# A change to a kernel

A Trainium2 kernel in raw Bass. Each change is traced through the code before it is run; then its result is given, and at the end why.

## The inputs

From the reference program:

~~~python
kernel_name = 'mk_early_fusion_d2_tok_img768_r4_3024fa'
~~~

The reference program's inputs, by name, type and shape:

~~~text
x: float32 [16, 3, 128, 128]
txt: float32 [16, 32, 192]
L0_tok_ln_weight: float32 [3840]
L0_tok_ln_bias: float32 [3840]
L0_tok_proj_weight: float32 [192, 3840]
L0_tok_proj_bias: float32 [192]
L0_attn_W_reduce: float32 [192, 96]
L0_attn_b_reduce: float32 [96]
L0_attn_W_qkv: float32 [96, 288]
L0_attn_b_qkv: float32 [288]
L0_attn_W_proj: float32 [96, 192]
L0_attn_b_proj: float32 [192]
L0_ffn_w_router: float32 [192, 8]
L0_ffn_wi: float32 [8, 192, 768]
L0_ffn_wo: float32 [8, 768, 192]
L1_attn_w_qkv: float32 [576, 192]
L1_attn_w_proj: float32 [192, 192]
L1_attn_b_proj: float32 [192]
L1_ffn_slot_params: float32 [192, 8, 4]
L1_ffn_scale: float32 []
L1_ffn_W_down: float32 [8, 192, 24]
L1_ffn_b_down: float32 [8, 24]
L1_ffn_W_up: float32 [8, 24, 192]
L1_ffn_b_up: float32 [8, 192]
~~~

## The kernel

This version passes the check below. Parts that the changes do not touch are left out, as marked.

~~~python
from contextlib import ExitStack
import concourse.bass as bass
from concourse import mybir
ALU = mybir.AluOpType
ACT = mybir.ActivationFunctionType
F32 = mybir.dt.float32
AX_X = mybir.AxisListType.X
B, C, IMG, PATCH = 16, 3, 128, 16
SIDE = IMG // PATCH
IMG_TOK = SIDE * SIDE
TXT_TOK = 32
N = IMG_TOK + TXT_TOK
D = 192
HD = D // 2
PAIRS = B // 2
PATCH_DIM = PATCH * PATCH * 5 * C
K_IN = C * PATCH * PATCH
K_HALO = C * 4 * PATCH
KT_IN = K_IN // 128
KT = KT_IN + 2
HALO2 = K_HALO - 128
W_TILES = 5 * KT_IN + 1
C1, HEADS0, HDIM0, SEGS = 96, 12, 8, 4
SEG = N // SEGS
GRP = 4
NGRP = HEADS0 // GRP
PADSEG = 32
SCALE0 = float(HDIM0) ** -0.5
E, F = 8, 768
S = 2 * N
CAP = int(2 * 1.25 * S / E)
PADCAP = 64
FT = F // 128
SLOTS = PAIRS * CAP
NS, PS_, HS = 8, 4, 24
NP = NS * PS_
LN_EPS = 1e-5
L1_EPS = 1e-12
L2_EPS = 1e-6
TINY = 1e-18
CONSTS = [("ident", 128), ("ones", 128), ("tri", 96), ("l1mask", 96), ("iota", CAP), ("vmask", 32),
# ... lines 42 to 46 left out
CONST_W = _at
def build(nc, xin, xhalo, txt, wtok, wtok2, lnw, lnb, tokbias, consts, wred, bred, wqkv0, bqkv0, wproj0, bproj0,
          wrouter, wi, wo, wq1, wkv1, wproj1, bproj1, slots, lscale, wdown, bdown, wup, bup, out):
    with ExitStack() as ctx:
        def sb(name, shape, dt=F32):
            return ctx.enter_context(nc.sbuf_tensor("sb_" + name, shape, dt))
        sems = {}
        def sem(name):
            if name not in sems:
                sems[name] = ctx.enter_context(nc.semaphore(name))
            return sems[name]
        PS = ctx.enter_context(nc.psum_tensor("banks", [128, 8, 512], F32))
        cst = sb("cst", [128, CONST_W])
        def const(name, rows=128):
            a, w = CONST_AT[name]
            return cst[0:rows, a:a + w]
# ... lines 63 to 73 left out
        w_eff = shared2[:, 2 * nx:2 * nx + KT * (D + 1)].rearrange("k (t n) -> k t n", t=KT)
# ... lines 75 to 107 left out
        logits_all = sb("logits", [N, B + 4, E])
        logits = logits_all[:, 4:]
        r_top = sb("r_top", [N, 6, B])
        r_e = sb("r_e", [N, 6, B, E])
        slot_of = sb("slot_of", [N, B, E])
        gate_of = sb("gate_of", [N, B, E])
# ... lines 114 to 116 left out
        comb = shared3[:, 0:4 * E * PADCAP].rearrange("t (q p e c) -> t q p e c", q=2, p=2, e=E)
# ... lines 118 to 156 left out
        def stand(eng):
            eng.sem_inc(sem("carried_" + ("ve" if eng is nc.vector else "pe")), 1)
        def flip(dst, src):
            rows = src.shape[0]
            return nc.tensor.transpose(dst, src, ident[0:rows, 0:rows])
        block = ctx.enter_context(nc.Block())
        @block.sync
        def _(sp):
            sp.dma_start(cst[:], consts).then_inc(sem("cst_in"), 16)
            sp.dma_start(ln_w[:], lnw).then_inc(sem("lnwb_in"), 16)
            sp.dma_start(ln_b[:], lnb).then_inc(sem("lnwb_in"), 16)
            sp.dma_start(tok_bias[:], tokbias.partition_broadcast(128)).then_inc(sem("tokbias_in"), 16)
            for c in range(3):
                a, b = c * 10, (c + 1) * 10 + (c == 2)
                sp.dma_start(w_tok[:, a:b], wtok[:, a:b]).then_inc(sem(f"wtok_in{c}"), 16)
            sp.dma_start(w_tok2[:], wtok2).then_inc(sem("wtok2_in"), 16)
            sp.dma_start(h[IMG_TOK:N], txt.rearrange("b t d -> t b d")).then_inc(sem("txt_in"), 16)
            for q in range(2):
                sp.dma_start(x_k[:, q, 0:KT - 1], xin[q]).then_inc(sem(f"x_in{q}"), 16)
                sp.dma_start(x_k[0:HALO2, q, KT - 1], xhalo[q]).then_inc(sem(f"x_in{q}"), 16)
            with sp.Fori(1, PAIRS // 2) as i:
                for q in range(2):
                    sp.wait_ge(sem("tok_ps"), i * 2 + (q - 1))
                    sp.dma_start(x_k[:, q, 0:KT - 1], xin[bass.ds(i * 2 + q, 1)]).then_inc(sem(f"x_in{q}"), 16)
                    sp.dma_start(x_k[0:HALO2, q, KT - 1], xhalo[bass.ds(i * 2 + q, 1)]).then_inc(sem(f"x_in{q}"), 16)
            n = 0
            for dst, src in [(w_red[:], wred), (b_red[:], bred), (w_qkv0[:], wqkv0), (b_qkv0[:], bqkv0),
                             (w_proj0[:], wproj0), (b_proj0[:], bproj0.partition_broadcast(N)),
                             (w_router[:], wrouter)]:
                sp.dma_start(dst, src).then_inc(sem("attn0_in"), 16)
            for dst, src in [(w_q1[:], wq1), (w_kv1[:], wkv1), (w_proj1[:], wproj1),
                             (b_proj1[:], bproj1.partition_broadcast(N)), (slot_raw[:], slots),
                             (l_scale[:], lscale.partition_broadcast(HD)), (w_down[:], wdown), (b_down[:], bdown),
                             (w_up[:], wup), (b_up[:], bup)]:
                sp.dma_start(dst, src).then_inc(sem("layer1_in"), 16)
            with sp.Fori(0, E // 2) as i:
                for q in range(2):
                    sp.wait_ge(sem("eo_ps"), i * 4 + 2 * q + 2)
                    sp.dma_start(wi_sl[:, q], wi[bass.ds(i * 2 + q, 1)]).then_inc(sem(f"wexp_in{q}"), 16)
                    sp.dma_start(wo_sl[:, q], wo[bass.ds(i * 2 + q, 1)]).then_inc(sem(f"wexp_in{q}"), 16)
            out_v = out.rearrange("b t d -> t b d")
            for b in range(0, B, 4):
                sp.wait_ge(sem("y_added"), b + 4)
                sp.dma_start(out_v[:, b:b + 4], h[:, b:b + 4]).then_inc(sem("stored"), 16)
            sp.wait_ge(sem("stored"), 16 * (B // 4))
        @block.gpsimd
        def _(gp):
            gp.memset(qT[:], 0.0).then_inc(sem("pads_zero"), 1)
            gp.memset(h_all[:, 0:4], 0.0).then_inc(sem("pads_zero"), 1)
            gp.memset(h_all[:, B + 4:B + 8], 0.0).then_inc(sem("pads_zero"), 1)
            gp.wait_ge(sem("w_eff"), KT)
            gp.wait_ge(sem("bias_row_ps"), 1)
            gp.memset(shared[:], 0.0).then_inc(sem("pads_zero"), 1)
            gp.wait_ge(sem("cst_in"), 16)
            gp.tensor_copy(w_eff[:, :, D], const("mult")).then_inc(sem("mult_ready"), 1)
            gp.wait_ge(sem("attn0_in"), 16 * 7)
            def keep_normalized(i):
                gp.wait_ge(sem("r_xn"), i * 4 + 4)
                gp.tensor_copy(xn2_all[:, bass.ds(i * 4, 4), :], xnr[:]).then_inc(sem("r_kept"), 1)
            with gp.Fori(0, B // 4) as i:
                gp.wait_ge(sem("a_xn"), i * 4 + 4)
                for p in range(4):
                    hp = h_all[:, bass.ds(i * 4 + (4 + p), 1), :]
                    gp.tensor_tensor(hp, hp, b_proj0[:].unsqueeze(1), ALU.add).then_inc(sem("h_biased"), 1)
                keep_normalized(i)
            keep_normalized(B // 4)
            with gp.Fori(0, PAIRS // 2) as i:
                for q in range(2):
                    gp.wait_ge(sem("disp_ps"), i * 4 + 2 * q + 2)
                    if q == 0:
                        gp.wait_ge(sem("r_kept"), B // 4 + 1)
                    gp.tensor_copy(x_disp[:, q], xn2[:, bass.ds(i * 4 + 2 * q, 2), :]).then_inc(sem("xdisp"), 1)
            gp.wait_ge(sem("layer1_in"), 16 * 10)
            gp.wait_ge(sem("xeT"), 2 * PAIRS + 4)
            gp.memset(shared3[:], 0.0).then_inc(sem("pads_zero"), 1)
            with gp.Fori(0, B // 4) as i:
                gp.wait_ge(sem("b_xn"), i * 4 + 4)
                for p in range(4):
                    hp = h[:, bass.ds(i * 4 + p, 1), :]
                    gp.tensor_tensor(hp, hp, b_proj1[:].unsqueeze(1), ALU.add).then_inc(sem("h_biased"), 1)
        @block.tensor
        def _(pe):
# ... lines 239 to 242 left out
            for t in range(W_TILES):
                if t % 10 == 0 and t < 30:
                    pe.wait_ge(sem(f"wtok_in{t // 10}"), 16)
                nc.tensor.matmul(PS[:, 0, 0:D], ln_b[:, t:t + 1].to_broadcast([128, 128]), w_tok[:, t],
                                 start=(t == 0), stop=False)
            pe.wait_ge(sem("wtok2_in"), 16)
            nc.tensor.matmul(PS[:, 0, 0:D], ln_b[0:HALO2, W_TILES:W_TILES + 1].to_broadcast([HALO2, 128]), w_tok2[:],
                             start=False, stop=True).then_inc(sem("bias_row_ps"), 1)
            pe.wait_ge(sem("w_eff"), KT)
            for t in range(KT):
                rows = 128 if t < KT - 1 else HALO2
                mm = nc.tensor.matmul(PS[:, 1, 0:D], ones[0:rows], w_eff[0:rows, t, 0:D], start=(t == 0), stop=(t == KT - 1))
            mm.then_inc(sem("col_sum_ps"), 1)
            pe.wait_ge(sem("mult_ready"), 1)
            with pe.Fori(0, PAIRS // 2) as i:
                for q in range(2):
                    pe.wait_ge(sem(f"x_in{q}"), i * 32 + 32)
                    pe.wait_ge(sem("tok_mid"), i * 2 + q + 1)
                    for t in range(KT):
                        rows = 128 if t < KT - 1 else HALO2
                        nc.tensor.matmul(PS[:, 2 + q, 0:D + 1], x_k[0:rows, q, t], w_eff[0:rows, t],
                                         start=(t == 0), stop=(t == KT - 1))
                    pe.wait_ge(sem("x_sq"), i * 2 + q + 1)
                    for t in range(KT):
                        rows = 128 if t < KT - 1 else HALO2
                        mm = nc.tensor.matmul(PS[:, 2 + q, 200:201], x_sq[0:rows, q, t], const("mult")[0:rows, t:t + 1],
                                              start=(t == 0), stop=(t == KT - 1))
                    mm.then_inc(sem("tok_ps"), 1)
            pe.wait_ge(sem("attn0_in"), 16 * 7)
            pe.wait_ge(sem("pads_zero"), 4)
            def route_products(i):
                for q in range(2):
                    pe.wait_ge(sem("r_xn"), i * 4 + 2 * q + 2)
                    if not isinstance(i, int):
                        pe.wait_ge(sem("a_vexp"), i * 4 + 2 * q + 2)
                    for p in range(2):
                        for kh in range(2):
                            mm = flip(PS[0:HD, 4 * q + 3, (kh * 2 + p) * N:(kh * 2 + p + 1) * N],
                                      xnr[:, 2 * q + p, kh * HD:(kh + 1) * HD])
                    mm.then_inc(sem("r_xnT_ps"), 1)
                for q in range(2):
                    pe.wait_ge(sem("r_xnT"), i * 2 + q + 1)
                    for p in range(2):
                        for kh in range(2):
                            mm = nc.tensor.matmul(PS[0:N, 4 * q + 3, 4 * N + p * E:4 * N + (p + 1) * E],
                                                  xnT[:, q, kh, p * N:(p + 1) * N], w_router[:, kh],
                                                  start=(kh == 0), stop=(kh == 1))
                    mm.then_inc(sem("r_logit_ps"), 1)
            with pe.Fori(0, B // 4) as i:
                for q in range(2):
                    pe.wait_ge(sem("a_xn"), i * 4 + 2 * q + 2)
                    for p in range(2):
                        for kh in range(2):
                            mm = flip(PS[0:HD, 4 * q, (kh * 2 + p) * N:(kh * 2 + p + 1) * N],
                                      xn[:, 2 * q + p, kh * HD:(kh + 1) * HD])
                    mm.then_inc(sem("a_xnT_ps"), 1)
                for q in range(2):
                    pe.wait_ge(sem("a_xnT"), i * 2 + q + 1)
                    for kh in range(2):
                        mm = nc.tensor.matmul(PS[0:C1, 4 * q + 1, 0:2 * N], w_red[:, kh], xnT[:, q, kh],
                                              start=(kh == 0), stop=(kh == 1))
                    mm.then_inc(sem("a_xr_ps"), 1)
                for q in range(2):
                    pe.wait_ge(sem("a_xrT"), i * 4 + 2 * q + 1)
                    for j in range(2):
                        mm = nc.tensor.matmul(PS[0:C1, 4 * q, j * 2 * N:(j + 1) * 2 * N], w_qkv0[:, j * C1:(j + 1) * C1],
                                              xrT[:, q], start=True, stop=True)
                    mm.then_inc(sem("a_qk_ps"), 1)
                for q in range(2):
                    pe.wait_ge(sem("a_xrT"), i * 4 + 2 * q + 2)
                    for p in range(2):
                        for s in range(SEGS):
                            mm = nc.tensor.matmul(PS[0:GRP * SEG, 4 * q + 2 + p, s * C1:(s + 1) * C1],
                                                  xr_rep[:, q, p * SEGS + s].rearrange("c r t -> c (r t)"),
                                                  w_qkv0[:, 2 * C1:3 * C1], start=True, stop=True)
                        mm.then_inc(sem("a_v_ps"), 1)
                for q in range(2):
                    pe.wait_ge(sem("a_qT"), i * 2 + q + 1)
                    pe.wait_ge(sem("a_kexp"), i * 2 + q + 1)
                    stand(pe)
                    for g in range(NGRP):
                        if g == 2:
# ... lines 325 to 348 left out
                                mm = nc.tensor.matmul(
                                    PS[g * 32:g * 32 + 32, 4 * q + 1, p * N + s * SEG:p * N + (s + 1) * SEG],
                                    v_exp[:, q, p, s, g * 32:g * 32 + 32], probT[:, q, p, g, s * PADSEG:s * PADSEG + SEG],
                                    start=True, stop=True)
                    mm.then_inc(sem("a_oT_ps"), 1)
                for q in range(2):
                    pe.wait_ge(sem("a_oT"), i * 2 + q + 1)
                    for p in range(2):
                        mm = nc.tensor.matmul(PS[0:N, 4 * q + 2, p * D:(p + 1) * D], oT[:, q, p * N:(p + 1) * N], w_proj0[:],
                                              start=True, stop=True)
                    mm.then_inc(sem("a_proj_ps"), 1)
            route_products(B // 4)
            pe.wait_ge(sem("r_choice"), 2)
            tri, one96 = const("tri", N), ones[0:N, 0:N]
            first, second = r_e[:, 2].rearrange("t (g p) e -> t p g e", p=2), r_e[:, 4].rearrange("t (g p) e -> t p g e", p=2)
            for k, p, terms in [(0, 0, [(tri, first[:, 0])]),
                                (0, 1, [(one96, first[:, 0]), (tri, first[:, 1])]),
                                (1, 0, [(one96, first[:, 0]), (one96, first[:, 1]), (tri, second[:, 0])]),
                                (1, 1, [(one96, first[:, 0]), (one96, first[:, 1]), (one96, second[:, 0]),
                                        (tri, second[:, 1])])]:
                dst = PS[0:N, 3, (k * 2 + p) * PAIRS * E:(k * 2 + p + 1) * PAIRS * E]
                for j, (lhs, rhs) in enumerate(terms):
                    mm = nc.tensor.matmul(dst, lhs, rhs, start=(j == 0), stop=(j == len(terms) - 1))
            mm.then_inc(sem("r_count_ps"), 1)
            with pe.Fori(0, PAIRS // 2) as i:
                for q in range(2):
                    pe.wait_ge(sem("xdisp"), i * 2 + q + 1)
                    pe.wait_ge(sem("onehot"), i * 4 + 2 * q + 2)
                    pe.wait_ge(sem("xeT"), i * 4 + 2 * q + 2)
                    for dh in range(2):
                        for p in range(2):
                            mm = nc.tensor.matmul(PS[0:HD, 4 + 2 * q + dh, 0:E * CAP],
                                                  x_disp[:, q, p, dh * HD:(dh + 1) * HD], onehot[:, q, p],
                                                  start=(p == 0), stop=(p == 1))
                        mm.then_inc(sem("disp_ps"), 1)
            pe.wait_ge(sem("xeT"), 2 * PAIRS + 4)
            with pe.Fori(0, E // 2) as i:
                for q in range(2):
                    pe.wait_ge(sem(f"wexp_in{q}"), i * 32 + 32)
                    for f in range(FT):
                        pe.wait_ge(sem("hidT"), i * 2 * FT + q * FT + f + 1)
                        for kh in range(2):
                            mm = nc.tensor.matmul(PS[:, f % 2, 0:SLOTS], wi_sl[:, q, kh, f * 128:(f + 1) * 128],
                                                  xeT[:, kh, bass.ds(i * 2 + q, 1)].rearrange("k e g c -> k (e g c)"),
                                                  start=(kh == 0), stop=(kh == 1))
                        mm.then_inc(sem("hid_ps"), 1)
                    for half in range(2):
                        pe.wait_ge(sem("e_out"), i * 8 + 4 * q + 2 * half + 2)
                        for gp_ in range(2):
                            for f in range(FT):
                                if half == 0 and gp_ == 0:
                                    pe.wait_ge(sem("hidT"), i * 2 * FT + q * FT + f + 3)
                                for z in range(2):
                                    g = half * 4 + gp_ * 2 + z
                                    mm = nc.tensor.matmul(PS[64 * z:64 * z + CAP, 2 + half, gp_ * D:(gp_ + 1) * D],
                                                          hidT[:, q, f, g * CAP:(g + 1) * CAP], wo_sl[:, q, f],
                                                          start=(f == 0), stop=(f == FT - 1), skip_group_check=True)
                        mm.then_inc(sem("eo_ps"), 1)
            pe.wait_ge(sem("e_out"), 4 * E + 4)
            pe.wait_ge(sem("layer1_in"), 16 * 10)
            def turn_comb(i):
                for q in range(2):
                    for p in range(2):
                        pe.wait_ge(sem("comb"), i * 4 + 2 * q + p + 1)
                        for ep in range(E // 2):
                            mm = flip(PS[:, 4 * q + p, ep * N:(ep + 1) * N],
                                      comb[:, q, p, 2 * ep:2 * ep + 2].rearrange("t e c -> t (e c)"))
                        mm.then_inc(sem("combT_ps"), 1)
            def combine(i):
                for q in range(2):
                    for p in range(2):
                        pe.wait_ge(sem("combT"), i * 4 + 2 * q + p + 1)
                        for ep in range(E // 2):
                            mm = nc.tensor.matmul(PS[0:N, 4 * q + 2, p * D:(p + 1) * D], combT[:, q, p, ep],
                                                  e_out[:, bass.ds(i * 2 + q, 1), ep].rearrange("s g d -> s (g d)"),
                                                  start=(ep == 0), stop=(ep == E // 2 - 1))
                    mm.then_inc(sem("moe_ps"), 1)
# ... lines 426 to 478 left out
            LAST = B // 4 - 1
# ... lines 480 to 560 left out
        def _(act):
            def rsqrt_seed(var, tmp, dst, eps, done):
                nc.scalar.activation(tmp, var, ACT.Ln, bias=eps).then_inc(sem("act_ln"), 1)
                act.wait_ge(sem("act_ln"), done)
                return nc.scalar.activation(dst, tmp, ACT.Exp, scale=-0.5)
# ... lines 566 to 579 left out
            act.wait_ge(sem("attn0_in"), 16 * 7)
            act.wait_ge(sem("pads_zero"), 4)
            def norm_seed(i):
                act.wait_ge(sem("a_mv"), i * 4 + 4)
                rsqrt_seed(mv[:, :, 1], rs_tmp[0:N, 0], rs_tmp[0:N, 1], eps[0:N],
                           i * 2 + LN0 + 1).then_inc(sem("a_seed"), 1)
            def route_seed(i):
                act.wait_ge(sem("r_mv"), i * 4 + 4)
                rsqrt_seed(mv[:, :, 1], rs_tmp[0:N, 0], rs_tmp[0:N, 1], eps[0:N],
                           i * 2 + LN0 + 2).then_inc(sem("r_seed"), 1)
            def route_drain(i):
                for q in range(2):
                    act.wait_ge(sem("r_xnT_ps"), i * 2 + q + 1)
                    nc.scalar.copy(xnT[:, q].rearrange("k a t -> k (a t)"), PS[0:HD, 4 * q + 3, 0:4 * N]
                                   ).then_inc(sem("r_xnT"), 1)
                for q in range(2):
                    act.wait_ge(sem("r_logit_ps"), i * 2 + q + 1)
                    nc.scalar.copy(logits_all[:, bass.ds(i * 4 + 2 * q, 2), :],
                                   PS[0:N, 4 * q + 3, 4 * N:4 * N + 2 * E].rearrange("t (p e) -> t p e", p=2)
                                   ).then_inc(sem("r_logit"), 1)
            norm_seed(0)
            with act.Fori(0, B // 4) as i:
                for q in range(2):
                    act.wait_ge(sem("a_xnT_ps"), i * 2 + q + 1)
                    nc.scalar.copy(xnT[:, q].rearrange("k a t -> k (a t)"), PS[0:HD, 4 * q, 0:4 * N]).then_inc(sem("a_xnT"), 1)
                route_seed(i)
                for q in range(2):
                    act.wait_ge(sem("a_xr_ps"), i * 2 + q + 1)
                    nc.scalar.activation(xrT[:, q], PS[0:C1, 4 * q + 1, 0:2 * N], ACT.Identity, bias=b_red[:]
                                         ).then_inc(sem("a_xrT"), 1)
                    nc.scalar.activation(xr_rep[:, q], PS[0:C1, 4 * q + 1, 0:2 * N].rearrange("c (a t) -> c a t", t=SEG)
                                         .unsqueeze(2).to_broadcast([C1, 2 * SEGS, GRP, SEG]), ACT.Identity, bias=b_red[:]
                                         ).then_inc(sem("a_xrT"), 1)
                for q in range(2):
                    act.wait_ge(sem("a_kexp"), i * 2 + q + 1)
                    nc.scalar.activation(qT[:, q, :, :, 0:SEG],
                                         PS[0:C1, 4 * q, 0:2 * N].rearrange("c (p s t) -> c p s t", p=2, s=SEGS),
                                         ACT.Identity, bias=b_qkv0[:, 0:1]).then_inc(sem("a_qT"), 1)
                for q in range(2):
                    act.wait_ge(sem("a_sub"), i * 2 + q + 1)
                    nc.scalar.activation(prob[:, q], prob[:, q], ACT.Exp, scale=SCALE0).then_inc(sem("a_exp"), 1)
                route_drain(i)
                norm_seed(i + 1)
                for q in range(2):
                    for p in range(2):
                        act.wait_ge(sem("a_probT_ps"), i * 4 + 2 * q + p + 1)
                        nc.scalar.copy(probT[:, q, p].rearrange("k g t -> k (g t)"),
                                       PS[0:GRP * SEG, 4 * q + (0 if p else 3), 0:NGRP * 128]).then_inc(sem("a_probT"), 1)
                for q in range(2):
                    act.wait_ge(sem("a_oT_ps"), i * 2 + q + 1)
                    nc.scalar.activation(oT[:, q], PS[0:C1, 4 * q + 1, 0:2 * N], ACT.Identity, bias=b_qkv0[:, 2:3]
                                         ).then_inc(sem("a_oT"), 1)
            route_seed(B // 4)
            route_drain(B // 4)
            LN1 = LN0 + 2 * (B // 4) + 3
            act.wait_ge(sem("r_shift"), 1)
            nc.scalar.activation(r_e[:, 1], r_e[:, 0], ACT.Exp).then_inc(sem("r_exp"), 1)
            with act.Fori(0, PAIRS // 2) as i:
                for q in range(2):
                    for dh in range(2):
                        act.wait_ge(sem("disp_ps"), i * 4 + 2 * q + dh + 5)
                        nc.scalar.copy(xeT[:, dh, :, bass.ds(i * 2 + q, 1)].rearrange("k e g c -> k e (g c)"),
                                       PS[0:HD, 4 + 2 * q + dh, 0:E * CAP].rearrange("k (e c) -> k e c", e=E)
                                       ).then_inc(sem("xeT"), 1)
            act.wait_ge(sem("slot_ss"), 1)
# ... lines 645 to 652 left out
            def drain_comb(i):
                for q in range(2):
                    for p in range(2):
                        act.wait_ge(sem("combT_ps"), i * 4 + 2 * q + p + 1)
                        nc.scalar.copy(combT[:, q, p].rearrange("s e t -> s (e t)"), PS[:, 4 * q + p, 0:E // 2 * N]
                                       ).then_inc(sem("combT"), 1)
            def linear_seed(i):
                act.wait_ge(sem("b_mv"), i * 4 + 4)
                rsqrt_seed(mv[:, :, 1], rs_tmp[0:N, 0], rs_tmp[0:N, 1], eps[0:N], i + LN1 + 1).then_inc(sem("b_seed"), 1)
            def drain_inputs(i):
                for q in range(2):
                    act.wait_ge(sem("b_xnT_ps"), i * 2 + q + 1)
                    nc.scalar.copy(xnT[:, q].rearrange("k a t -> k (a t)"), PS[0:HD, 4 * q + 3, 0:4 * N]
                                   ).then_inc(sem("b_xnT"), 1)
            def drain_keys(i):
                for q in range(2):
                    for p in range(2):
                        act.wait_ge(sem("b_kv"), i * 4 + 2 * q + p + 1)
                        nc.scalar.activation(abs_k[:, q, p], PS[0:N, 4 * q + p, 0:D], ACT.Abs).then_inc(sem("b_absk"), 1)
                    act.wait_ge(sem("b_q_ps"), i * 2 + q + 1)
                    nc.scalar.copy(q1T[:, q].rearrange("k a t -> k (a t)"), PS[0:HD, 4 * q + 2, 0:4 * N]).then_inc(sem("b_q1T"), 1)
            def drain_outputs(i):
                for q in range(2):
                    act.wait_ge(sem("b_oT_ps"), i * 2 + q + 1)
                    nc.scalar.copy(o1T[:, q].rearrange("k p a t -> k (p a t)"), PS[0:HD, 4 * q, 0:4 * N]
                                   ).then_inc(sem("b_o1T"), 1)
            def soft_seed(j):
                act.wait_ge(sem("s_var"), 2 * j + 2)
                rsqrt_seed(soft_st[:, 0:2], soft_st[:, 2:4], soft_st[:, 4:6], 0.0, LN2 + j + 1).then_inc(sem("s_seed"), 1)
            def soft_drain(j):
                act.wait_ge(sem("s_dsp_ps"), j + 1)
                if j > 0:
                    act.wait_ge(sem("s_xt_ps"), j)
                nc.scalar.copy(dsp[:], PS[0:N, 5, 0:128]).then_inc(sem("s_dsp"), 1)
                act.wait_ge(sem("s_cmbT_ps"), j + 1)
                nc.scalar.copy(cmbT[:, j], PS[:, 6, 0:N]).then_inc(sem("s_cmbT"), 1)
                act.wait_ge(sem("s_xt_ps"), j + 1)
                nc.scalar.copy(x_tT[:, :, j * 128:(j + 1) * 128], PS[0:HD, 7, 0:256].rearrange("k (a s) -> k a s", a=2)
                               ).then_inc(sem("s_xtT"), 1)
            LAST = B // 4 - 1
# ... lines 693 to 726 left out
        def _(ve):
            def refine(var, eps, seed, t, dst, base, per, i, k):
                def tick(ins, j):
                    ins.then_inc(sem("dve_newton"), 1)
                    ve.wait_ge(sem("dve_newton"), i * (4 * per) + (base + 4 * k + j))
                tick(ve.scalar_tensor_tensor(t[0], var, eps, seed, ALU.add, ALU.mult), 1)
                tick(ve.tensor_tensor(t[1], t[0], seed, ALU.mult), 2)
                tick(ve.tensor_scalar(t[2], t[1], -0.5, 1.5, ALU.mult, ALU.add), 3)
                tick(ve.tensor_tensor(dst, t[2], seed, ALU.mult), 4)
# ... lines 736 to 741 left out
            for t in range(KT - 1):
                shifts = range(5 * t, 5 * t + 5) if t < KT_IN else range(5 * t, 5 * t + 1)
                for k in shifts:
# ... lines 745 to 752 left out
                    if k == shifts[-1]:
                        ins.then_inc(sem("w_eff"), 1)
                    else:
                        ins.then_inc(sem("fold"), 1)
                        n += 1
            ve.wait_ge(sem("wtok2_in"), 16)
            ve.tensor_scalar(w_eff[0:HALO2, KT - 1, 0:D], w_tok2[:], ln_w[0:HALO2, W_TILES:W_TILES + 1], None,
                             ALU.mult).then_inc(sem("w_eff"), 1)
            ve.wait_ge(sem("bias_row_ps"), 1)
            ve.wait_ge(sem("tokbias_in"), 16)
# ... lines 763 to 768 left out
            with ve.Fori(0, PAIRS // 2) as i:
                for q in range(2):
# ... lines 771 to 783 left out
                    for p in range(2):
                        rows = slice(p * IMG_TOK, (p + 1) * IMG_TOK)
                        ve.scalar_tensor_tensor(h[0:IMG_TOK, bass.ds(i * 4 + 2 * q + p, 1), :].rearrange("t b d -> t (b d)"),
                                                tok_mid[rows], st[rows, 9:10], bias_row[rows], ALU.mult, ALU.add
                                                ).then_inc(sem("h_tok"), 1)
            NW0 = 4 * PAIRS
            def moments(i, np_, name, base, per, at=4):
                stand(ve)
                for p in range(np_):
                    ve.bn_stats(stat6[:, p], h_all[:, bass.ds(i * np_ + (at + p), 1), :].rearrange("t b d -> t (b d)")
                                ).then_inc(sem("stat6"), 1)
                for p in range(np_):
                    ve.wait_ge(sem("stat6"), i * per + (base + p + 1))
                    stand(ve)
                    ve.bn_aggr(mv[:, p], stat6[:, p]).then_inc(sem(name + "_mv"), 1)
            def normalize(i, np_, name, dst, scale, at=4):
                for p in range(np_):
                    ve.tensor_scalar(dst[:, p], h_all[:, bass.ds(i * np_ + (at + p), 1), :].rearrange("t b d -> t (b d)"),
                                     mv[:, p, 0:1], scale[0:N, p:p + 1], ALU.subtract, ALU.mult).then_inc(sem(name), 1)
            tmp4 = [rs_tmp[0:N, 2], rs_tmp[0:N, 3], rs_tmp[0:N, 4]]
            ve.wait_ge(sem("txt_in"), 16)
            ve.wait_ge(sem("h_tok"), B)
            ve.wait_ge(sem("attn0_in"), 16 * 7)
            hm = const("headmask", C1).unsqueeze(2).to_broadcast([C1, GRP, 2 * N])
            vm = const("vmask", GRP * SEG)
            every_key = [128, NGRP, 2 * GRP, SEG]
            def norm_rest(i):
                ve.wait_ge(sem("a_seed"), i + 1)
                refine(mv[:, :, 1], LN_EPS, rs_tmp[0:N, 1], tmp4, rs[0:N], NW0, 2, i, 0)
                normalize(i, 4, "a_xn", xn, rs)
            def route_norm(i):
                moments(i, 4, "r", 4, 8, at=0)
                ve.wait_ge(sem("r_seed"), i + 1)
                refine(mv[:, :, 1], LN_EPS, rs_tmp[0:N, 1], tmp4, rs[0:N], NW0, 2, i, 1)
                normalize(i, 4, "r_xn", xnr, rs, at=0)
            ve.wait_ge(sem("pads_zero"), 4)
            moments(0, 4, "a", 0, 8)
            norm_rest(0)
            with ve.Fori(0, B // 4) as i:
                route_norm(i)
                for q in range(2):
                    ve.wait_ge(sem("a_qk_ps"), i * 2 + q + 1)
                    ve.scalar_tensor_tensor(k_exp[:, q], PS[0:C1, 4 * q, 2 * N:4 * N].unsqueeze(1).to_broadcast([C1, GRP, 2 * N]),
                                            b_qkv0[:, 1:2], hm, ALU.add, ALU.mult).then_inc(sem("a_kexp"), 1)
                for q in range(2):
                    for p in range(2):
                        ve.wait_ge(sem("a_v_ps"), i * 4 + 2 * q + p + 1)
                        ve.tensor_tensor(v_exp[:, q, p].rearrange("k s (g c) -> k (s g) c", g=NGRP),
                                         PS[0:GRP * SEG, 4 * q + 2 + p, 0:SEGS * C1].rearrange("k (a c) -> k a c", c=32),
                                         vm.unsqueeze(1).to_broadcast([GRP * SEG, SEGS * NGRP, 32]), ALU.mult
                                         ).then_inc(sem("a_vexp"), 1)
                for q in range(2):
                    s_ps = PS[:, 4 * q:4 * q + NGRP, 0:2 * GRP * SEG].rearrange("q g (h k) -> q g h k", k=SEG)
                    pr = prob[:, q].rearrange("q g p (h k) -> q g (p h) k", k=SEG)
                    ve.wait_ge(sem("a_s_ps"), i * 2 + q + 1)
                    ve.tensor_reduce(smax[:, q], s_ps, AX_X, ALU.max).then_inc(sem("a_max"), 1)
                    ve.wait_ge(sem("a_max"), i * 2 + q + 1)
                    ve.tensor_tensor(pr, s_ps, smax[:, q].unsqueeze(3).to_broadcast(every_key), ALU.subtract
                                     ).then_inc(sem("a_sub"), 1)
                moments(i + 1, 4, "a", 0, 8)
                for q in range(2):
                    pr = prob[:, q].rearrange("q g p (h k) -> q g (p h) k", k=SEG)
# ... lines 846 to 849 left out
                    ve.wait_ge(sem("a_sum"), i * 4 + 2 * q + 2)
                    ve.tensor_tensor(pr, pr, ssum[:, q].unsqueeze(3).to_broadcast(every_key), ALU.mult
                                     ).then_inc(sem("a_prob"), 1)
                ve.wait_ge(sem("a_xnT_ps"), i * 2 + 2)
                norm_rest(i + 1)
                for q in range(2):
                    ve.wait_ge(sem("a_proj_ps"), i * 2 + q + 1)
                    ve.wait_ge(sem("h_biased"), i * 4 + 4)
                    hp = h[:, bass.ds(i * 4 + 2 * q, 2), :]
                    ve.tensor_tensor(hp, hp, PS[0:N, 4 * q + 2, 0:2 * D].rearrange("t (p d) -> t p d", p=2), ALU.add
                                     ).then_inc(sem("a_h"), 1)
                ve.wait_ge(sem("r_kept"), i + 1)
                ve.wait_ge(sem("r_xnT_ps"), i * 2 + 2)
                ve.wait_ge(sem("a_h"), i * 2 + 2)
            route_norm(B // 4)
            NW1 = NW0 + 8 * (B // 4) + 12
            def wide(x):
                return x.unsqueeze(2).to_broadcast([N, B, E])
            step = [0]
            def then(ins):
                step[0] += 1
                ins.then_inc(sem("r_step"), 1)
                ve.wait_ge(sem("r_step"), step[0])
            rev = const("rev", N).unsqueeze(1).to_broadcast([N, B, E])
            ve.wait_ge(sem("r_logit"), PAIRS + 2)
            then(ve.tensor_reduce(r_top[:, 0], logits[:], AX_X, ALU.max))
            ve.tensor_tensor(r_e[:, 0], logits[:], wide(r_top[:, 0]), ALU.subtract).then_inc(sem("r_shift"), 1)
            def pick(src, best, tmp, dst):
                then(ve.tensor_tensor(tmp, src, wide(best), ALU.is_equal))
                then(ve.tensor_tensor(tmp, tmp, rev, ALU.mult))
                then(ve.tensor_reduce(r_top[:, 1], tmp, AX_X, ALU.max))
                return ve.tensor_tensor(dst, tmp, wide(r_top[:, 1]), ALU.is_equal)
            then(pick(logits[:], r_top[:, 0], r_e[:, 5], r_e[:, 2]))
            then(ve.scalar_tensor_tensor(r_e[:, 3], r_e[:, 2], -3e38, logits[:], ALU.mult, ALU.add))
            then(ve.tensor_reduce(r_top[:, 2], r_e[:, 3], AX_X, ALU.max))
            pick(r_e[:, 3], r_top[:, 2], r_e[:, 5], r_e[:, 4]).then_inc(sem("r_choice"), 2)
            ve.wait_ge(sem("r_choice"), 2)
            ve.wait_ge(sem("r_exp"), 1)
            then(ve.tensor_reduce(r_top[:, 3], r_e[:, 1], AX_X, ALU.add))
            then(ve.reciprocal(r_top[:, 4], r_top[:, 3]))
            then(ve.tensor_tensor(r_e[:, 0], r_e[:, 1], wide(r_top[:, 4]), ALU.mult))
            then(ve.tensor_tensor(r_e[:, 5], r_e[:, 2], r_e[:, 4], ALU.add))
            then(ve.tensor_tensor(gate_of[:], r_e[:, 0], r_e[:, 5], ALU.mult))
            ve.wait_ge(sem("r_count_ps"), 1)
            count = PS[0:N, 3, 0:4 * PAIRS * E].rearrange("t (k p g e) -> t k g p e", k=2, p=2, g=PAIRS)
            four = lambda x: x.rearrange("t (g p) e -> t g p e", p=2)
            then(ve.tensor_tensor(four(r_e[:, 0]), four(r_e[:, 2]), count[:, 0], ALU.mult))
            then(ve.tensor_tensor(four(r_e[:, 1]), four(r_e[:, 4]), count[:, 1], ALU.mult))
            then(ve.scalar_tensor_tensor(slot_of[:], r_e[:, 0], -1.0, r_e[:, 1], ALU.add, ALU.add))
            iota = const("iota", N).unsqueeze(1).to_broadcast([N, E, CAP])
            def place(b):
                return slot_of[:, bass.ds(b, 1), :].rearrange("t b e -> t (b e)").unsqueeze(2).to_broadcast([N, E, CAP])
            with ve.Fori(0, PAIRS // 2) as i:
                for q in range(2):
                    ve.wait_ge(sem("disp_ps"), i * 4 + 2 * q + 2)
                    for p in range(2):
                        ve.tensor_tensor(onehot[:, q, p].rearrange("t (e c) -> t e c", e=E), iota,
                                         place(i * 4 + (2 * q + p)), ALU.is_equal).then_inc(sem("onehot"), 1)
            ve.wait_ge(sem("layer1_in"), 16 * 10)
            ve.tensor_tensor(slot_sq[:], slot_raw[:], slot_raw[:], ALU.mult).then_inc(sem("slot_step"), 1)
# ... lines 910 to 917 left out
            ve.wait_ge(sem("slot_step"), 3)
            ve.tensor_scalar(slot_s[:, 1], slot_s[:, 5], L2_EPS, None, ALU.add).then_inc(sem("slot_step"), 1)
            ve.wait_ge(sem("slot_step"), 4)
            ve.reciprocal(slot_s[:, 2], slot_s[:, 1]).then_inc(sem("slot_step"), 1)
            ve.wait_ge(sem("slot_step"), 5)
            ve.tensor_scalar(slot_s[:, 5], slot_s[:, 2], l_scale[:], None, ALU.mult).then_inc(sem("slot_step"), 1)
            ve.wait_ge(sem("slot_step"), 6)
            for a in range(2):
                ve.tensor_tensor(slot_n[:, a].rearrange("k (n s) -> k n s", n=NS),
                                 slot_raw[:, a].rearrange("k (n s) -> k n s", n=NS),
                                 slot_s[:, 5, a * PS_:(a + 1) * PS_].unsqueeze(1).to_broadcast([HD, NS, PS_]), ALU.mult
                                 ).then_inc(sem("slot_n"), 1)
            ve.wait_ge(sem("pads_zero"), 4)
            with ve.Fori(0, E // 2) as i:
                for q in range(2):
                    for half in range(2):
                        ve.wait_ge(sem("eo_ps"), i * 4 + 2 * q + half + 5)
                        for z in range(2):
                            ve.tensor_copy(
                                e_out[64 * q:64 * q + CAP, half * 4 + z:half * 4 + z + 3:2, bass.ds(i, 1)].rearrange("s g e d -> s g (e d)"),
                                PS[64 * z:64 * z + CAP, 2 + half, 0:2 * D].rearrange("s (g d) -> s g d", g=2)
                            ).then_inc(sem("e_out"), 1)
            ve.wait_ge(sem("layer1_in"), 16 * 10)
            l1m = const("l1mask", HD)
            ve.wait_ge(sem("pads_zero"), 5)
            def build_comb(i):
                for q in range(2):
                    for p in range(2):
                        cm = comb[:, q, p, :, 0:CAP]
                        b = i * 4 + (2 * q + p)
                        ve.tensor_tensor(cm, iota, place(b), ALU.is_equal).then_inc(sem("comb_hot"), 1)
                        ve.wait_ge(sem("comb_hot"), i * 4 + 2 * q + p + 1)
                        g = gate_of[:, bass.ds(b, 1), :].rearrange("t b e -> t (b e)").unsqueeze(2).to_broadcast([N, E, CAP])
                        ve.tensor_tensor(cm, cm, g, ALU.mult).then_inc(sem("comb"), 1)
            def add_combined(i):
                for q in range(2):
                    ve.wait_ge(sem("moe_ps"), i * 2 + q + 1)
                    hp = h[:, bass.ds(i * 4 + 2 * q, 2), :]
                    ve.tensor_tensor(hp, hp, PS[0:N, 4 * q + 2, 0:2 * D].rearrange("t (p d) -> t p d", p=2), ALU.add
                                     ).then_inc(sem("moe_h"), 1)
                ve.wait_ge(sem("moe_h"), i * 2 + 2)
                moments(i, 4, "b", 2 * B + 8, 4)
                ve.wait_ge(sem("b_seed"), i + 1)
                refine(mv[:, :, 1], LN_EPS, rs_tmp[0:N, 1], tmp4, rs[0:N], NW1, 1, i, 0)
                normalize(i, 4, "b_xn", xn, rs)
            def linear_middle(i):
# ... lines 964 to 990 left out
            def add_projected(i):
                for q in range(2):
                    ve.wait_ge(sem("b_proj_ps"), i * 2 + q + 1)
                    ve.wait_ge(sem("h_biased"), i * 4 + (B + 4))
                    hp = h[:, bass.ds(i * 4 + 2 * q, 2), :]
                    ve.tensor_tensor(hp, hp, PS[0:N, 4 * q + 1, 0:2 * D].rearrange("t (p d) -> t p d", p=2), ALU.add
                                     ).then_inc(sem("b_h"), 1)
            def soft_rows(j):
                ve.wait_ge(sem("b_h"), 2 * j + 4)
                moments(j, 4, "s", 3 * B + 8, 4)
                ve.wait_ge(sem("s_mv"), j * 4 + 4)
                ve.tensor_scalar(soft_st[:, 0], mv[:, :, 1], LN_EPS, None, ALU.add).then_inc(sem("s_var"), 1)
# ... lines 1003 to 1007 left out
                def tick(ins, k):
                    ins.then_inc(sem("s_scale"), 1)
                    ve.wait_ge(sem("s_scale"), j * 5 + k)
# ... lines 1011 to 1016 left out
            def soft_weights(j):
# ... lines 1018 to 1021 left out
                if j > 0:
                    ve.wait_ge(sem("s_cmbT_ps"), j)
                ve.tensor_tensor(cmb[:], log, c_st[:, 0].unsqueeze(2).to_broadcast([N, 4, NP]), ALU.subtract
                                 ).then_inc(sem("s_csub"), 1)
                ve.wait_ge(sem("s_logT_ps"), j + 1)
                ve.tensor_reduce(d_st[:, 0:1], PS[:, 4, 0:N], AX_X, ALU.max, negate=True).then_inc(sem("s_dmax"), 1)
                ve.wait_ge(sem("s_dexp"), j + 1)
                ve.reciprocal(d_st[:, 2:3], d_st[:, 1:2]).then_inc(sem("s_soft"), 1)
                ve.wait_ge(sem("s_soft"), j * 4 + 2)
                ve.tensor_scalar(dspT[:], dspT[:], d_st[:, 2:3], None, ALU.mult).then_inc(sem("s_dspT"), 1)
                ve.wait_ge(sem("s_cexp"), j + 1)
                ve.tensor_reduce(c_st[:, 1], cmb[:], AX_X, ALU.add).then_inc(sem("s_soft"), 1)
                ve.wait_ge(sem("s_soft"), j * 4 + 3)
                ve.reciprocal(c_st[:, 2], c_st[:, 1]).then_inc(sem("s_soft"), 1)
                ve.wait_ge(sem("s_soft"), j * 4 + 4)
                ve.tensor_tensor(cmb[:], cmb[:], c_st[:, 2].unsqueeze(2).to_broadcast([N, 4, NP]), ALU.mult
                                 ).then_inc(sem("s_cmb"), 1)
            LAST = B // 4 - 1
            NW2 = NW1 + 4 * (B // 4)
            build_comb(0)
            add_combined(0)
            with ve.Fori(0, LAST) as i:
                ve.wait_ge(sem("combT_ps"), i * 4 + 4)
                build_comb(i + 1)
                linear_middle(i)
                add_combined(i + 1)
                add_projected(i)
            soft_rows(0)
            linear_middle(LAST)
            soft_rows(1)
            add_projected(LAST)
            soft_rows(2)
            soft_weights(0)
            soft_rows(3)
            for j in range(1, 4):
                soft_weights(j)
            upm = const("upmask", HD)
            for mh in range(2):
                ve.wait_ge(sem("s_gelu"), mh + 1)
                m = upm[:, mh * NS:(mh + 1) * NS].unsqueeze(2).to_broadcast([HD, NS, PS_]).unsqueeze(1)
                hv = hidS[:, mh].rearrange("k (b n s) -> k b n s", b=B, n=NS)
                for n in range(NS):
# ... lines 1064 to 1072 left out
def constants():
# ... lines 1074 to 1080 left out
    c["iota"] = np.tile(np.arange(CAP), (128, 1))
    c["vmask"] = (r[:GRP * SEG, None] // SEG == r[None, :32] // HDIM0)
    c["upmask"] = np.concatenate([(r[:HD, None] // HS + mh * 4 == r[None, :NS]) for mh in range(2)], axis=1)
    c["rev"] = np.tile(E - np.arange(E), (128, 1))
# ... lines 1085 to 1087 left out
    m[:KT_IN] = np.tile((1 + inner[:, None] + inner[None, :]).reshape(-1), C).reshape(KT_IN, 128)
# ... lines 1089 to 1096 left out
def halo(t):
    import numpy as np
    return np.concatenate([t[..., 1:-1, 0], t[..., 1:-1, -1], t[..., 0, 1:-1], t[..., -1, 1:-1]], axis=-1)
def kernel(**inputs):
# ... lines 1101 to 1104 left out
    P = PATCH
# ... lines 1106 to 1114 left out
    def fold(t):
        t = t.reshape(-1, P, P, 5, C).transpose(3, 4, 1, 2, 0)
        win = np.zeros((5, C, P + 2, P + 2, t.shape[-1]), np.float32)
        for s, (dy, dx) in enumerate([(0, 0), (0, -1), (0, 1), (-1, 0), (1, 0)]):
            win[s, :, 1 + dy:1 + dy + P, 1 + dx:1 + dx + P] = t[s]
        inn = win[:, :, 1:-1, 1:-1].reshape(5, KT_IN, 128, -1).transpose(2, 1, 0, 3).reshape(128, 5 * KT_IN, -1)
        ring = [win[1][:, 1:-1, 0], win[2][:, 1:-1, -1], win[3][:, 0, 1:-1], win[4][:, -1, 1:-1]]
        ring = np.stack(ring, 1).reshape(K_HALO, -1)
        return np.concatenate([inn, ring[:128, None]], 1), ring[128:]
    wtok, wtok2 = fold(v["L0_tok_proj_weight"])
    def columns(t):
        a, b = fold(t[None])
        out = np.zeros((128, W_TILES + 1), np.float32)
        out[:, :W_TILES] = a[..., 0]
        out[:HALO2, W_TILES] = b[:, 0]
        return out
    def halves(w):
        return w.reshape(2, HD, -1).transpose(1, 0, 2)
    wqkv1 = v["L1_attn_w_qkv"].T
    arrays = {
# ... lines 1135 to 1148 left out
        "bup": np.tile(np.repeat(v["L1_ffn_b_up"], PS_, axis=0), (4, 1)),
# ... lines 1150 to 1152 left out
    for name, a in arrays.items():
        a = np.ascontiguousarray(a)
        feeds[f"in_{name}"] = a
        args[name] = nc.dram_tensor(f"in_{name}", a.shape, F32, kind="ExternalInput").ap()
    args["out"] = nc.dram_tensor("out_0", (B, N, D), F32, kind="ExternalOutput").ap()
# ... lines 1158 to 1161 left out
~~~

## The check

Each version is built for the chip and then run in the instruction-level simulator with its race detector on. The run must end, and the outputs must be finite and agree with the reference within bounds. A version can fail by a data race, a semaphore race, a deadlock, NaN or inf, wrong values, a read of memory that it has not written, or a refusal by the build. The simulator fills memory that was never written with NaN and refuses most reads of bytes that still belong to an earlier tile.

## Change 1, to the kernel above

~~~diff
--- before.py
+++ after.py
@@ -201,14 +201,14 @@
             sp.wait_ge(sem("stored"), 16 * (B // 4))
         @block.gpsimd
         def _(gp):
+            gp.wait_ge(sem("cst_in"), 16)
+            gp.tensor_copy(w_eff[:, :, D], const("mult")).then_inc(sem("mult_ready"), 1)
             gp.memset(qT[:], 0.0).then_inc(sem("pads_zero"), 1)
             gp.memset(h_all[:, 0:4], 0.0).then_inc(sem("pads_zero"), 1)
             gp.memset(h_all[:, B + 4:B + 8], 0.0).then_inc(sem("pads_zero"), 1)
             gp.wait_ge(sem("w_eff"), KT)
             gp.wait_ge(sem("bias_row_ps"), 1)
             gp.memset(shared[:], 0.0).then_inc(sem("pads_zero"), 1)
-            gp.wait_ge(sem("cst_in"), 16)
-            gp.tensor_copy(w_eff[:, :, D], const("mult")).then_inc(sem("mult_ready"), 1)
             gp.wait_ge(sem("attn0_in"), 16 * 7)
             def keep_normalized(i):
                 gp.wait_ge(sem("r_xn"), i * 4 + 4)
@@ -303,13 +303,13 @@
                                               start=(kh == 0), stop=(kh == 1))
                     mm.then_inc(sem("a_xr_ps"), 1)
                 for q in range(2):
-                    pe.wait_ge(sem("a_xrT"), i * 4 + 2 * q + 1)
+                    pe.wait_ge(sem("a_xrT"), i * 4 + q + 1)
                     for j in range(2):
                         mm = nc.tensor.matmul(PS[0:C1, 4 * q, j * 2 * N:(j + 1) * 2 * N], w_qkv0[:, j * C1:(j + 1) * C1],
                                               xrT[:, q], start=True, stop=True)
                     mm.then_inc(sem("a_qk_ps"), 1)
                 for q in range(2):
-                    pe.wait_ge(sem("a_xrT"), i * 4 + 2 * q + 2)
+                    pe.wait_ge(sem("a_xrT"), i * 4 + q + 3)
                     for p in range(2):
                         for s in range(SEGS):
                             mm = nc.tensor.matmul(PS[0:GRP * SEG, 4 * q + 2 + p, s * C1:(s + 1) * C1],
@@ -358,7 +358,7 @@
                                               start=True, stop=True)
                     mm.then_inc(sem("a_proj_ps"), 1)
             route_products(B // 4)
-            pe.wait_ge(sem("r_choice"), 2)
+            pe.wait_ge(sem("r_first"), 1)
             tri, one96 = const("tri", N), ones[0:N, 0:N]
             first, second = r_e[:, 2].rearrange("t (g p) e -> t p g e", p=2), r_e[:, 4].rearrange("t (g p) e -> t p g e", p=2)
             for k, p, terms in [(0, 0, [(tri, first[:, 0])]),
@@ -368,6 +368,8 @@
                                         (tri, second[:, 1])])]:
                 dst = PS[0:N, 3, (k * 2 + p) * PAIRS * E:(k * 2 + p + 1) * PAIRS * E]
                 for j, (lhs, rhs) in enumerate(terms):
+                    if (k, p, j) == (1, 0, 2):
+                        pe.wait_ge(sem("r_choice"), 2)
                     mm = nc.tensor.matmul(dst, lhs, rhs, start=(j == 0), stop=(j == len(terms) - 1))
             mm.then_inc(sem("r_count_ps"), 1)
             with pe.Fori(0, PAIRS // 2) as i:
@@ -602,14 +604,15 @@
                 for q in range(2):
                     act.wait_ge(sem("a_xnT_ps"), i * 2 + q + 1)
                     nc.scalar.copy(xnT[:, q].rearrange("k a t -> k (a t)"), PS[0:HD, 4 * q, 0:4 * N]).then_inc(sem("a_xnT"), 1)
-                route_seed(i)
                 for q in range(2):
                     act.wait_ge(sem("a_xr_ps"), i * 2 + q + 1)
                     nc.scalar.activation(xrT[:, q], PS[0:C1, 4 * q + 1, 0:2 * N], ACT.Identity, bias=b_red[:]
                                          ).then_inc(sem("a_xrT"), 1)
+                for q in range(2):
                     nc.scalar.activation(xr_rep[:, q], PS[0:C1, 4 * q + 1, 0:2 * N].rearrange("c (a t) -> c a t", t=SEG)
                                          .unsqueeze(2).to_broadcast([C1, 2 * SEGS, GRP, SEG]), ACT.Identity, bias=b_red[:]
                                          ).then_inc(sem("a_xrT"), 1)
+                route_seed(i)
                 for q in range(2):
                     act.wait_ge(sem("a_kexp"), i * 2 + q + 1)
                     nc.scalar.activation(qT[:, q, :, :, 0:SEG],
@@ -811,8 +814,9 @@
                 ve.wait_ge(sem("a_seed"), i + 1)
                 refine(mv[:, :, 1], LN_EPS, rs_tmp[0:N, 1], tmp4, rs[0:N], NW0, 2, i, 0)
                 normalize(i, 4, "a_xn", xn, rs)
+            def route_moments(i):
+                moments(i, 4, "r", 4, 8, at=0)
             def route_norm(i):
-                moments(i, 4, "r", 4, 8, at=0)
                 ve.wait_ge(sem("r_seed"), i + 1)
                 refine(mv[:, :, 1], LN_EPS, rs_tmp[0:N, 1], tmp4, rs[0:N], NW0, 2, i, 1)
                 normalize(i, 4, "r_xn", xnr, rs, at=0)
@@ -820,11 +824,12 @@
             moments(0, 4, "a", 0, 8)
             norm_rest(0)
             with ve.Fori(0, B // 4) as i:
-                route_norm(i)
+                route_moments(i)
                 for q in range(2):
                     ve.wait_ge(sem("a_qk_ps"), i * 2 + q + 1)
                     ve.scalar_tensor_tensor(k_exp[:, q], PS[0:C1, 4 * q, 2 * N:4 * N].unsqueeze(1).to_broadcast([C1, GRP, 2 * N]),
                                             b_qkv0[:, 1:2], hm, ALU.add, ALU.mult).then_inc(sem("a_kexp"), 1)
+                route_norm(i)
                 for q in range(2):
                     for p in range(2):
                         ve.wait_ge(sem("a_v_ps"), i * 4 + 2 * q + p + 1)
@@ -861,6 +866,7 @@
                 ve.wait_ge(sem("r_kept"), i + 1)
                 ve.wait_ge(sem("r_xnT_ps"), i * 2 + 2)
                 ve.wait_ge(sem("a_h"), i * 2 + 2)
+            route_moments(B // 4)
             route_norm(B // 4)
             NW1 = NW0 + 8 * (B // 4) + 12
             def wide(x):
@@ -879,7 +885,8 @@
                 then(ve.tensor_tensor(tmp, tmp, rev, ALU.mult))
                 then(ve.tensor_reduce(r_top[:, 1], tmp, AX_X, ALU.max))
                 return ve.tensor_tensor(dst, tmp, wide(r_top[:, 1]), ALU.is_equal)
-            then(pick(logits[:], r_top[:, 0], r_e[:, 5], r_e[:, 2]))
+            pick(logits[:], r_top[:, 0], r_e[:, 5], r_e[:, 2]).then_inc(sem("r_first"), 1)
+            ve.wait_ge(sem("r_first"), 1)
             then(ve.scalar_tensor_tensor(r_e[:, 3], r_e[:, 2], -3e38, logits[:], ALU.mult, ALU.add))
             then(ve.tensor_reduce(r_top[:, 2], r_e[:, 3], AX_X, ALU.max))
             pick(r_e[:, 3], r_top[:, 2], r_e[:, 5], r_e[:, 4]).then_inc(sem("r_choice"), 2)
@@ -927,6 +934,17 @@
                                  slot_raw[:, a].rearrange("k (n s) -> k n s", n=NS),
                                  slot_s[:, 5, a * PS_:(a + 1) * PS_].unsqueeze(1).to_broadcast([HD, NS, PS_]), ALU.mult
                                  ).then_inc(sem("slot_n"), 1)
+            ve.wait_ge(sem("pads_zero"), 5)
+            def build_comb(i):
+                for q in range(2):
+                    for p in range(2):
+                        cm = comb[:, q, p, :, 0:CAP]
+                        b = i * 4 + (2 * q + p)
+                        ve.tensor_tensor(cm, iota, place(b), ALU.is_equal).then_inc(sem("comb_hot"), 1)
+                        ve.wait_ge(sem("comb_hot"), i * 4 + 2 * q + p + 1)
+                        g = gate_of[:, bass.ds(b, 1), :].rearrange("t b e -> t (b e)").unsqueeze(2).to_broadcast([N, E, CAP])
+                        ve.tensor_tensor(cm, cm, g, ALU.mult).then_inc(sem("comb"), 1)
+            build_comb(0)
             ve.wait_ge(sem("pads_zero"), 4)
             with ve.Fori(0, E // 2) as i:
                 for q in range(2):
@@ -940,15 +958,6 @@
             ve.wait_ge(sem("layer1_in"), 16 * 10)
             l1m = const("l1mask", HD)
             ve.wait_ge(sem("pads_zero"), 5)
-            def build_comb(i):
-                for q in range(2):
-                    for p in range(2):
-                        cm = comb[:, q, p, :, 0:CAP]
-                        b = i * 4 + (2 * q + p)
-                        ve.tensor_tensor(cm, iota, place(b), ALU.is_equal).then_inc(sem("comb_hot"), 1)
-                        ve.wait_ge(sem("comb_hot"), i * 4 + 2 * q + p + 1)
-                        g = gate_of[:, bass.ds(b, 1), :].rearrange("t b e -> t (b e)").unsqueeze(2).to_broadcast([N, E, CAP])
-                        ve.tensor_tensor(cm, cm, g, ALU.mult).then_inc(sem("comb"), 1)
             def add_combined(i):
                 for q in range(2):
                     ve.wait_ge(sem("moe_ps"), i * 2 + q + 1)
@@ -1038,7 +1047,6 @@
                                  ).then_inc(sem("s_cmb"), 1)
             LAST = B // 4 - 1
             NW2 = NW1 + 4 * (B // 4)
-            build_comb(0)
             add_combined(0)
             with ve.Fori(0, LAST) as i:
                 ve.wait_ge(sem("combT_ps"), i * 4 + 4)
~~~

### Trace

1. Hunks in order.
- gpsimd: the `w_eff[:, :, D]` copy and its `cst_in` wait move ahead of the memsets and of the waits on `w_eff` and `bias_row_ps`. It touches `mult_ready`.
- PE: the `a_xrT` thresholds become `i*4+q+1` and `i*4+q+3`. They guard matmuls into banks 4q and 4q+2+p.
- PE: the counting group starts on `r_first`, and the `r_choice` wait moves to term (1,0,2), bank 3.
- ACT: both `xrT` activations now precede both `xr_rep` ones, and `route_seed(i)` moves behind all four.
- VE: `route_norm` is split. `route_moments` stays at the loop top and the rest follows `k_exp`. The tail calls both.
- VE: the first `pick` increments `r_first` instead of `r_step`.
- VE: `build_comb` and its call for 0 move before the expert loop, with a `pads_zero` 5 wait. It touches `comb`, `comb_hot`, `comb_ps` consumers.

2. The gpsimd copy. Could column D collide with the fold writes? The printed fold write for the halo goes to `w_eff[0:HALO2, KT - 1, 0:D]`, and the column sum reads `w_eff[0:rows, t, 0:D]`. Column D (index 192) is outside both. `const("mult")` is read after `cst_in` reaches 16. PE reads column D after `mult_ready` 1. The other fold writes and the layout of `shared` are left out, so whether token work now overlaps the memset of `shared` is not decided here.

3. The gpsimd counts. `pads_zero` still rises 1, 2, 3, 4 in the same order, and PE, ACT and VE wait for 4 before attention. Those thresholds hold.

4. The `a_xrT` counts. Trip 0: ACT now increments for xrT q0 (1), xrT q1 (2), xr_rep q0 (3), xr_rep q1 (4). PE waits 1 and 2 for the key products, then 3 and 4 for the value products. Trip 1: 5, 6, then 7, 8. Trip 3: 13, 14, then 15, 16. Each value names the right producer. The second `xr_rep` loop has no wait of its own, but `a_xr_ps` for both q was already awaited on ACT. Data for `xrT` and `xr_rep` is covered.

5. Bank 4q+1 is now read by `xr_rep` while PE may write bank 4q with query and key products. These are banks 1 and 5 against 0 and 4, so there is no collision. Scores later write bank 4q+1, after PE has waited for `a_xrT` 4 and `a_qT`. That is closed by `pe.wait_ge(sem("a_xrT"), i * 4 + q + 3)` at q=1.

6. What did `route_seed(i)` order by standing before the xr activations? It holds `act.wait_ge(sem("r_mv"), i * 4 + 4)`. The `r_mv` increments come from VE at the top of trip i, after the previous trip's end, where VE runs `ve.wait_ge(sem("a_h"), i * 2 + 2)`. So in the old order `a_xrT` of trip 1 (5 and up) implied `r_mv` 8, and that implied `a_h` 2: both residual adds of trip 0 had finished. In the new order `a_xrT` 5 to 8 are issued before that wait. What then depended on it?

7. The residual add of trip 0 reads `PS[0:N, 4 * q + 2, 0:2 * D]`, banks 2 and 6. PE's first write to those banks in trip 1 is the value product, `PS[0:GRP * SEG, 4 * q + 2 + p, s * C1:(s + 1) * C1]`. For q=0, p=0 that is bank 2, columns 0 to 383, the very columns (2·192 = 384) being read. PE filled the bank in trip 0 with the projection and incremented `a_proj_ps` to 1 and 2. It then passes to trip 1.

8. Every wait of PE from there to the value product:
- `a_xn` 6 and 8. VE issues these in `norm_rest(i + 1)`, which stands before the residual adds of trip 0. They say nothing about the adds.
- `a_xnT` 3 and 4. ACT increments these after `a_xnT_ps`, a PE semaphore. ACT's preceding work in trip 0 is `a_oT`, waiting on `a_oT_ps`.
- `a_xrT` 5, 6, 7, 8. ACT now reaches these after `a_xr_ps` 3 and 4 alone, again PE's.
None carries VE's `a_h`. The `a_kexp` wait, whose VE increment lies behind the adds, comes later on PE, with the scores. The left-out PE lines 325 to 348 stand in trip 0 before its projection, so they cannot wait for that add.

9. Could the add always finish first through some other path? It waits for `a_proj_ps` and for `h_biased` `i*4+4`, a gpsimd result. Gpsimd's bias adds have no link to PE's progress in trip 1. `sp` takes no part, and the loops are per-engine `Fori` with no printed all-engine barrier. A slow bias add or a slow VE leaves the PSUM read of bank 2 unordered against PE's overwrite. The Trainium skill (PSUM page) says a TensorE write and a VectorE read in one bank and quadrant at once is a collision, without arbitration. The overwrite would also destroy the projection sum. Trips 2 and 3 repeat it with `a_xrT` 11 and 15; trip 0 has no earlier add.

10. Is the new ACT position otherwise sound? `route_seed(i)` waits for `r_mv`, which VE produces in `route_moments(i)` before its `a_qk_ps` wait, so no cycle forms. ACT then does `qT` after `a_kexp`, issued by VE before `route_norm`. `r_seed` is already incremented by then. The Newton indices base 4..8 keep their order. No hang appears.

11. The router split. `r_first` 1 follows `r_e[:, 2]`. PE's first five terms read only `first`, and term (1,0,2) is the first to read `second`, behind `r_choice` 2. Bank 3 was last read by ACT's logits drain, which VE awaited through `r_logit` before `r_first`. `step[0]` is counted in Python, so dropping one `then` shifts both sides equally.

12. `build_comb(0)` early. `pads_zero` 5 needs `xeT` 20, which is 4 plus 16 from ACT's dispatch loop. That loop depends on the `onehot` work already issued by VE, so the wait can be met. `place` reads `slot_of`, complete through `then`, and `comb` counts 1 to 4 are unchanged. Part of the aliasing in `shared3` is left out; the memset itself precedes the write.

13. Weighing. Counts, liveness and router data hold up. The fault is the lost edge from the residual add to the next value product in banks 2 and 6, existing on trips 1 to 3. Values may come out right on a favourable schedule, but a detector of unordered accesses should report the PE write against the VE read first. A smaller uncertainty is whether hidden layout adds another conflict around the memset of `shared`. The forecast is a data race.

Verdict before the run: it fails with a data race (chance of passing: 8 in 100).

### Result

The version failed with a data race.

~~~text
PsumBankConflict: PSUM bank conflict (core 0): PE WRITE(banks) and the earlier DVE READ(banks) both use PSUM bank 2, partitions 0-31, and nothing orders them: the earlier instruction is DVE instruction #189 and engine PE is only synchronized with DVE instructions through #188.
Prior Instruction I-2411 : DVE TensorTensor out=[dt.float32@sb_h_set:R[DVE_tmp_2416][[4608, 96], [1, 384]]] in=[dt.float32@sb_h_set:R[DVE_tmp_2416][[4608, 96], [1, 384]], dt.float32@banks_set+1024:[[4096, 96], [1, 384]]] op=AluOpType.add  update:S[a_h]++1
Current Instruction I-468 :  PE Matmult wait:S[a_xrT]>=R[PE_tmp_465] out=[dt.float32@banks_set+1024:[[4096, 96], [1, 96]]] in=[dt.float32@sb_w_qkv0_set+192:[[288, 96], [1, 96]], dt.float32@sb_xr_rep_set:[[1536, 96], [1, 96]]] start_tensor_calc=True stop_tensor_calc=True tile_size=(128, 128) tile_position=(0, 0) 
~~~

## Trying a fix

Steps 6 to 8 found it: DVE #189 is the `a_h` add reading bank 2; PE, synchronized through #188, overwrites it at I-468. Moving `route_seed(i)` behind the `a_xrT` increments dropped `r_mv`. PE itself must await `r_mv` at `i * 4 + 4` before its value products, leaving ACT's new order intact.

~~~diff
--- before.py
+++ after.py
@@ -309,4 +309,5 @@
                                               xrT[:, q], start=True, stop=True)
                     mm.then_inc(sem("a_qk_ps"), 1)
+                pe.wait_ge(sem("r_mv"), i * 4 + 4)
                 for q in range(2):
                     pe.wait_ge(sem("a_xrT"), i * 4 + q + 3)
~~~

VE increments `r_mv` for trip i only after waiting for both `a_h` adds of the previous trip, so one wait covers banks 2 and 6. `route_moments(i)` stands before the `a_qk_ps` waits and needs nothing from trip i's value products, so no cycle forms. The later router and early `build_comb(0)` counts also hold. The remaining risk is a second fault in left-out aliasing, since the run stopped in the attention loop. Chance of passing: 88 in 100.

The patched version passed the check.

The run confirms that the added wait closes the fault and that the early copy, router split and early `build_comb(0)` pass with it; the patched version was not run on a chip. It cures the race with more order than needed: the value products also wait for the moments and for VectorE's `r_kept` and `r_xnT_ps` waits. "must await `r_mv`" is too strong: `a_h` at `i * 2` names both adds directly, though that wait was not run.

## Why change 1 failed

The deciding rule comes from the message and the Trainium skill's PSUM page: accesses of two engines to one bank and quadrant must be ordered. Before the change, `route_seed(i)` stood ahead of the `xrT` activations, so each `a_xrT` increment told PE that the previous trip's adds had ended.

On a chip, overlap raises `PSUM_COLLISION`, and an early write replaces the projection sum; how often timing permits it is not run.

The trace in hindsight. Steps 6 to 8 decided it, and they hold. Recounted, `a_xrT` 7, 11 and 15 for q=0 and `xeT` 20 hold.

Two slips that decide nothing. Step 1, "`comb_ps` consumers": the printed semaphore is `combT_ps`. Step 10, "base 4..8": `refine` with k=1 ticks 5 to 8 above its base.

Step 2 left the layout of `shared` open as left out; the patched version keeps the early `w_eff` copy, the router split and the early `build_comb(0)`, so the check accepts them. Step 8 placed the left-out PE lines 325 to 348 by position only.

To carry over. When a wait on one engine is moved behind its increments, list what a third engine learned through those increments, and check the next trip's accesses to each buffer or PSUM bank against the other engines' accesses in the previous trip.
